# Transformer tower: patch embedding, state-space mixer, causal attention, expert routing

A Trainium2 kernel in raw Bass, and a series of changes to it. Each change is traced through the code, then its result is given.

The kernel keeps one hand-written instruction stream per engine inside a block, and semaphores order the streams. TensorE embeds patches, runs the mixer and projections, and then walks 24 attention steps per batch. Each step issues one pair of logit tiles into PSUM banks 3 to 6; most steps also issue row-maximum slots into banks 0 to 2, and later steps of the last batch issue side beats for normalisation and routing. VectorE reduces the row maxima, splits them into two parts and places them as extra rows 96:104 of `QT`; ScalarE takes the exponentials into `PT`, and bank 7 accumulates the weighted values. DMA queues stack split keys and queries into `KT` and `QT`, and afterwards load gates and tokens for the expert matmuls, which reuse the PSUM banks.

## The inputs

The reference program's inputs, by name, type and shape:

~~~text
x: float32 [4, 64, 128, 64]
L0_tok_W: float32 [64, 1152]
L0_attn_dt: float32 [64, 16]
L0_attn_B_w: float32 [16, 64]
L0_attn_C_w: float32 [64, 16]
L0_attn_conv_w: float32 [64, 1, 4]
L0_attn_conv_b: float32 [64]
L0_attn_in_w: float32 [128, 64]
L0_attn_in_b: float32 [128]
L0_attn_out_w: float32 [64, 64]
L0_attn_out_b: float32 [64]
L0_attn_gamma: float32 [64]
L0_attn_beta: float32 [64]
L0_ffn_ln1_w: float32 [64]
L0_ffn_ln2_w: float32 [64]
L0_ffn_wq: float32 [64, 64]
L0_ffn_wk: float32 [32, 64]
L0_ffn_wv: float32 [32, 64]
L0_ffn_wo: float32 [64, 64]
L0_ffn_router_w: float32 [8, 64]
L0_ffn_w1: float32 [8, 170, 64]
L0_ffn_w2: float32 [8, 64, 170]
L0_ffn_w3: float32 [8, 170, 64]
~~~

## The kernel

This version passes the check below. Parts that the changes do not touch are left out, as marked.

~~~python
from contextlib import ExitStack
import numpy as np
import concourse.bass as bass
from concourse import mybir
ALU = mybir.AluOpType
ACT = mybir.ActivationFunctionType
AX = mybir.AxisListType
F32 = mybir.dt.float32
F32R = mybir.dt.float32r
BF16 = mybir.dt.bfloat16
P = 128
BATCH, CHAN, TIME, VARS = 4, 64, 128, 64
PATCH, STRIDE = 16, 8
NPATCH = TIME // STRIDE
TOK = VARS * NPATCH
PAIRS = BATCH // 2
HALF = TOK // 2
NM = NPATCH // 2
NFREQ = PATCH // 2 + 1
STATE = 16
TAPS = 4
HEADS, KV, HD = 4, 2, 16
SBLK = TOK // P
EXPERTS, HID = 8, 170
EPAIRS = EXPERTS // 2
HTILES = 3
REST = HID - P
CHUNKS = BATCH * 2
NEG = -1e30
PARAMS = [("in_x", 128), ("in_r", 128), ("ssm_dt", 32), ("ssm_B", 32), ("ssm_C", 128), ("out_w", 128),
          ("wq", 128), ("wq_rot", 128), ("wk", 64), ("wk_rot", 64), ("wv", 32), ("wo", 64), ("router", 16),
          ("conv_w", 4), ("conv_b", 1), ("in_b_x", 1), ("in_b_r", 1), ("out_b", 1), ("gamma", 1), ("beta", 1),
          ("ln1", 1), ("ln2", 1),
          ("center", 128), ("chan_mean", 128), ("bn_mean", 128), ("den_sel", 128), ("ident", 128),
          ("ident2", 64), ("pick0", 64), ("pick1", 64), ("expert_id", 8), ("eps5", 1), ("eps6", 1), ("head_rows", 4)]
def param_columns():
    at, out = 0, {}
    for name, width in PARAMS:
        out[name] = (at, width)
        at += width
    return out, at
HEAD_ORDER = [0, 2, 1, 3]
def max_units():
    units = []
    for tb, s0 in [(tb, 0) for tb in range(SBLK)] + [(tb, 4) for tb in range(4, SBLK)]:
        n = min(tb + 1 - s0, 4)
        heads = 4 // n if n < 3 else 1
        for h in range(0, HEADS, heads):
            units.append((tb, s0, n, h, heads))
    return units
def max_slots(units):
    first = sum(u[0] < 4 for u in units)
    slots = [("unit", i) for i in range(len(units))]
    slots.insert(first + 2, ("turn", 0))
    return first, slots + [("turn", 1)]
def prob_groups():
    return [(0, j) for j in range(SBLK // 2)] + [(1, j) for j in range(SBLK)]
def vit_tower(nc, x, tok_W, params_d, dft_d, rope_d, masks_d, w1_d, w3_d, w2_d, out):
    cols, NPARAM = param_columns()
    units, groups = max_units(), prob_groups()
    NU, NG = len(units), len(groups)
    FIRST, slot_list = max_slots(units)
    SLOTS = len(slot_list)
    ready_at = slot_list.index(("turn", 0)) + 1
    UNITS = 2 * PAIRS
    with ExitStack() as ctx:
        def sb(name, shape, dt=F32):
            return ctx.enter_context(nc.sbuf_tensor(name, shape, dt))
        def sem(name):
            return ctx.enter_context(nc.semaphore(name))
        ps = ctx.enter_context(nc.psum_tensor("ps", [P, 8, HALF], F32))
        XSLOT = (NM + 1) * STRIDE * VARS
# ... lines 73 to 77 left out
        H = sb("H", [P, PAIRS, TOK])
# ... lines 79 to 83 left out
        QT = sb("QT", [P, 2, KV, TOK], F32R)
        KT = sb("KT", [P, 2, HEADS, TOK], F32R)
        small = sb("small", [P, 72])
        negmax = sb("negmax", [P, 2, 4, HEADS, 2], F32R)
        w_dram = nc.dram_tensor("routing_weights", [EXPERTS, BATCH * TOK], F32, kind="Internal").ap()
        def par(name, rows=slice(0, P)):
            a, w = cols[name]
            return params[rows, a:a + w]
        def tile(i):
            return work[:, i * TOK:(i + 1) * TOK]
        def cut(t, c):
            return t[:, HALF * c:HALF * (c + 1)]
        xs = [early[:, XSLOT * i:XSLOT * (i + 1)].rearrange("p (m r v) -> p m r v", r=STRIDE, v=VARS) for i in range(3)]
        normed = early[:, 0:2 * TOK].rearrange("p (a t) -> p a t", a=PAIRS)
        V = early[:, 2 * TOK:4 * TOK].rearrange("p (b j g d) -> p b j g d", b=BATCH, j=SBLK, g=KV)
        PT = early[:, 4 * TOK:12 * TOK].rearrange("p (i h t) -> p i h t", i=4, h=HEADS)
# ... lines 100 to 129 left out
        NW = EPAIRS * HTILES * P
# ... lines 131 to 164 left out
        high3 = sem("high3"); split3 = sem("split3"); base_ready = sem("base_ready")
        tok_in = [sem(f"tok_in{b}") for b in range(BATCH)]
        logit_ready = sem("logit_ready"); rdiff = sem("rdiff"); rexp = sem("rexp"); rw_ready = sem("rw_ready")
        wT_ready = sem("wT_ready"); wT_out = sem("wT_out"); w_stored = sem("w_stored")
        moe_w_in = sem("moe_w_in"); w2_in = sem("w2_in"); w_high = sem("w_high"); w_split = sem("w_split")
        gates_in = [[sem(f"gates_in{b}{q}") for q in range(EPAIRS)] for b in range(BATCH)]
        h1_ready = sem("h1_ready"); h3_ready = sem("h3_ready"); silu_ready = sem("silu_ready"); hid_ready = sem("hid_ready")
        hid_used = sem("hid_used"); y2_ready = sem("y2_ready"); gy_ready = sem("gy_ready"); acc_step = sem("acc_step")
        fin_ready = sem("fin_ready"); fin_out = sem("fin_out")
        stored = [sem(f"stored{i}") for i in range(2)]
        dve_step = sem("dve_step"); act_step = sem("act_step"); pool_step = sem("pool_step")
        block = ctx.enter_context(nc.Block())
        rot_items = [("q", 0, 0), ("q", 0, 1), ("k", 0, 0), ("k", 0, 1), ("q", 1, 0), ("q", 1, 1)]
        NB = 2 * NG
        NHALF = NB // 3
        AHEAD = 27
        def slots_until(b, k):
            if k < NHALF:
                start, left = (ready_at, SLOTS - ready_at) if b == 0 else (AHEAD, SLOTS - AHEAD)
                return SLOTS * b + start + min(left, -(-left * (k + 1) // (NHALF - 1)))
            if b == BATCH - 1:
                return SLOTS * BATCH
            return SLOTS * (b + 1) + -(-AHEAD * (k + 1 - NHALF) // (NB - NHALF))
        def slot_bank(b, i):
            return (SLOTS * b + i) % 3
        def beats(p, batches_den):
            return [("den", b, c) for b in batches_den for c in range(2)]
        def tail(p):
            return ([("wo", p, c) for c in range(2)] + [("var", p, c) for c in range(2)]
                    + [("route", p, 0)] + [("pick", p, i) for i in range(5)] + [("turn", p, 0)])
        side_order = beats(0, (0, 1)) + tail(0) + beats(1, (2,)) + beats(1, (3,)) + tail(1)
        NSA = 7 + 11
        attn_at = {}
        for i in range(NSA):
            attn_at.setdefault((BATCH - 1, NHALF + (i * (NB - NHALF)) // NSA), []).append(i)
        moe_when = {"den1": (2, 3, 4), "wo0": (5, 5, 6), "wo1": (7, 7, 8), "var0": (10, 11, 12), "var1": (10, 11, 13),
                    "route0": (15, 15, 16), "pick0": (17, 17, 18), "pick1": (19, 19, 20), "pick2": (21, 21, 22),
                    "pick3": (23, 23, 24), "pick4": (25, 25, 26), "turn0": (28, 29, 29)}
        moe_at = [{}, {}, {}]
        for i in range(NSA, len(side_order)):
            name, _, c = side_order[i]
            for e, n in enumerate(moe_when[name + str(c)]):
                moe_at[e].setdefault(n, []).append(i)
        side_bank, side_before, last_on = [], [], {}
        for i, (name, _, c) in enumerate(side_order):
            if name == "pick":
                side_bank.append(None)
                side_before.append(None)
                continue
            bank = (len(side_bank) % 3) if i < NSA else 7 if name == "turn" else 6 + c
            side_before.append(last_on.get(bank))
            side_bank.append(bank)
            last_on[bank] = i
        def den_index(b, c):
            return 2 * b + c
        def used_after(t):
            m, i = divmod(t, HTILES)
            return 2 * m + 1 + i
        def stack_queries(queue, b):
            p, buf, h0 = b // 2, b % 2, CHAN * (b % 2)
            for grp, part in enumerate((high, high, low)):
                for g in range(KV):
                    src = h0 + 32 * g
                    queue.dma_start(QT[32 * grp:32 * grp + 32, buf, g, :].bitcast(F32),
                                    part[src:src + 32, p, :].bitcast(F32)).then_inc(queries_in[b], 16)
        @block.sync
        def _(sp):
            def load_x(b):
                v = x[b].rearrange("c (m s r) v -> s c m (r v)", s=2, r=STRIDE)
                for s in range(2):
                    rows = slice(CHAN * s, CHAN * (s + 1))
                    sp.dma_start(xs[b % 3][rows, 0:NM].rearrange("p m r v -> p m (r v)"), v[s]).then_inc(x_in[b], 16)
                    sp.dma_start(xs[b % 3][rows, NM],
                                 x[b, :, TIME - 1:TIME, :].broadcast_to([CHAN, STRIDE, VARS])).then_inc(x_in[b], 16)
            for b in range(3):
                load_x(b)
            sp.dma_start(masks[:], masks_d.rearrange("m p s -> p m s")).then_inc(masks_in, 16)
            sp.wait_ge(patches_ready, 1)
            load_x(3)
            sp.wait_ge(cy_ready, UNITS)
            sp.dma_start(cos_t, rope_d[0]).then_inc(rope_in, 16)
            sp.dma_start(sin_t, rope_d[1]).then_inc(rope_in, 16)
            def stack_keys(b):
                p, buf = b // 2, b % 2
                sp.wait_ge(rot_split, 4)
                if b == 0:
                    sp.wait_ge(kt_blank, 1)
                if b >= 2:
                    sp.wait_ge(logits_t, NB * (b - 1))
                for grp, part in enumerate((khigh, klow, khigh)):
                    for h in range(HEADS):
                        src = 64 * p + 32 * (b % 2) + HD * (h // 2)
                        dst = 32 * grp + HD * (h % 2)
                        sp.dma_start(KT[dst:dst + HD, buf, h, :].bitcast(F32),
                                     part[src:src + HD, :].bitcast(F32)).then_inc(keys_in[buf], 16)
            stack_keys(0)
            stack_keys(1)
            sp.wait_ge(v_ready, 2)
            sp.wait_ge(rot_split, len(rot_items))
            for rows in (slice(0, CHAN), slice(CHAN, P)):
                sp.dma_start(w1_raw[rows], w1_d).then_inc(moe_w_in, 16)
                sp.dma_start(w3_raw[rows], w3_d).then_inc(moe_w_in, 16)
            sp.dma_start(w2.rearrange("p q s o -> p (q s o)"), w2_d).then_inc(w2_in, 16)
            for b in (2, 3):
                stack_keys(b)
            for p in range(PAIRS):
                sp.wait_ge(split3, 2 * (p + 1))
                for b in (2 * p, 2 * p + 1):
                    rows = slice(CHAN * (b % 2), CHAN * (b % 2) + CHAN)
                    sp.dma_start(toks[b][0:CHAN].bitcast(F32), part_high[p][rows].bitcast(F32)).then_inc(tok_in[b], 16)
                    sp.dma_start(toks[b][CHAN:P].bitcast(F32), part_low[p][rows].bitcast(F32)).then_inc(tok_in[b], 16)
                sp.wait_ge(wT_out, p + 1)
                for j in range(SBLK):
                    sp.dma_start(w_dram[:, 2 * TOK * p:2 * TOK * (p + 1)].rearrange(
                        "e (b j s) -> j b e s", b=2, j=SBLK)[j], wT[16 * j:16 * (j + 1)]).then_inc(w_stored, 16)
                sp.wait_ge(w_stored, 16 * SBLK * (p + 1))
                for b in (2 * p, 2 * p + 1):
                    if b == 0:
                        sp.wait_ge(pv_done, NG * BATCH - 2)
                    if b == 1:
                        sp.wait_ge(pv_done, NG * BATCH)
                    if b >= 2:
                        sp.wait_ge(gy_ready, 2 * EPAIRS * (b - 1))
                    for e in range(EXPERTS):
                        sp.dma_start(gates[CHAN * (e % 2):CHAN * (e % 2 + 1), b % 2, e // 2, :],
                                     w_dram[e:e + 1, TOK * b:TOK * (b + 1)].broadcast_to([CHAN, TOK])
                                     ).then_inc(gates_in[b][e // 2], 16)
        @block.gpsimd
        def _(pool):
            done = [0]
            def settle(ins):
                done[0] += 1
                ins.then_inc(pool_step, 1)
                pool.wait_ge(pool_step, done[0])
            pool.memset(spec[:], 0.0).then_inc(spec_blank, 1)
            pool.memset(xpad[:, 0:TAPS - 1], 0.0).then_inc(pads_blank, 1)
            pool.wait_ge(weff_ready, 1)
            pool.memset(zeros, 0.0).then_inc(pads_blank, 1)
            pool.wait_ge(pads_blank, 2)
            settle(pool.memset(kt_flat.bitcast(F32), 0.0))
            pool.wait_ge(params_in, 16)
            for h in range(HEADS):
                for buf in range(2):
                    ins = pool.tensor_scalar(KT[96:104, buf, h, :], zeros[96:104], par("head_rows", slice(96, 104))[:, h:h + 1],
                                             None, ALU.add)
            ins.then_inc(kt_blank, 1)
            pool.wait_ge(kt_blank, 1)
            pool.wait_ge(patches_ready, BATCH)
            flatV = V.rearrange("p b j g d -> p (b j g) d")
            settle(pool.memset(flatV[:, :, HD:32], 0.0))
            pool.memset(flatV[:, :, HD:HD + 1], 1.0).then_inc(v_blank, 1)
            for i in range(len(rot_items)):
                pool.wait_ge(rot_taken, 2 * i + 2)
                a, b = cut(prod_cos, i % 2), cut(prod_sin, i % 2)
                pool.tensor_tensor(a, a, b, ALU.add).then_inc(rot_sum, 1)
            pool.wait_ge(rot_split, len(rot_items))
            for b in (2, 3):
                pool.wait_ge(logits_t, NB * (b - 1))
                stack_queries(pool, b)
            def parts_and_base(p):
                for c in range(2):
                    pool.wait_ge(high3, 2 * p + c + 1)
                    pool.tensor_tensor(cut(part_low[p], c), cut(flat, c), cut(part_high[p], c).bitcast(F32),
                                       ALU.subtract).then_inc(split3, 1)
                    h = cut(H[:, p, :], c)
                    pool.tensor_tensor(h, h, cut(mix[:, p, :], c), ALU.add).then_inc(base_ready, 1)
            pool.wait_ge(moe_w_in, 64)
            pool.wait_ge(logits_t, NB * 3)
            pool.wait_ge(keys_in[1], 2 * 12 * 16)
            pool.wait_ge(scores_ready, NU * BATCH)
            pool.tensor_copy(w1_high, w1_raw).then_inc(w_high, 1)
            pool.tensor_copy(w3_high, w3_raw).then_inc(w_high, 1)
# ... lines 337 to 356 left out
        def _(act):
            done = [0]
            def settle(ins):
                done[0] += 1
                ins.then_inc(act_step, 1)
                act.wait_ge(act_step, done[0])
# ... lines 363 to 367 left out
            def patches_out(b):
                act.wait_ge(patches_ready, b + 1)
                dst = H[CHAN * (b % 2):CHAN * (b % 2 + 1), b // 2, :].rearrange("c (v m two) -> c two m v", m=NM, two=2)
                for two in range(2):
                    act.activation(dst[:, two], ps[CHAN * two:CHAN * (two + 1), b, :].rearrange("c (m v) -> c m v", v=VARS),
                                   ACT.Copy).then_inc(h_ready, 1)
            def mixer_norm(p):
                for c in range(2):
# ... lines 376 to 387 left out
            def mixer_decay(p):
                rows = slice(32 * p, 32 * p + 32)
                for c in range(2):
                    act.wait_ge(ssm_ready, 2 * p + c + 1)
                    act.activation(cut(dA, c)[rows], ps[rows, 4 + c, :], ACT.Exp).then_inc(dA_ready, 1)
# ... lines 393 to 422 left out
            def high_part(i):
                kind, p, c = rot_items[i]
                act.wait_ge(rot_sum, i + 1)
                act.activation(cut(high[:, p, :] if kind == "q" else khigh, c), cut(prod_cos, i % 2),
                               ACT.Copy).then_inc(rot_high, 1)
            def place_values(b):
                act.wait_ge(v_ready, b % 2 + 1)
                act.wait_ge(v_blank, 1)
                p = b // 2
                act.activation(V[:, b, :, :, 0:HD].rearrange("p j g d -> p (j g) d"),
                               ps[:, 4 + b % 2, 2 * P * p:2 * P * (p + 1)].rearrange("p (n d) -> p n d", d=HD),
                               ACT.Copy).then_inc(v_placed, 1)
            for i in range(4):
                high_part(i)
# ... lines 437 to 443 left out
            def side(i):
                name, a, c = side_order[i]
                bank = side_bank[i]
                if name == "den":
                    n = den_index(a, c)
                    act.wait_ge(den_ready, n + 1)
                    if n >= 2:
                        act.wait_ge(attn_ready, n - 1)
                    settle(act.activation(cut(rden, n % 2), ps[:, bank, :], ACT.Ln))
                    act.activation(cut(rden, n % 2), cut(rden, n % 2), ACT.Exp, scale=-1.0).then_inc(rden_ready, 1)
                elif name == "var":
                    act.wait_ge(var3_ready, 2 * a + c + 1)
                    settle(act.activation(cut(inv3, c), ps[:, bank, :], ACT.Ln, bias=par("eps6")))
                    act.activation(cut(inv3, c), cut(inv3, c), ACT.Exp, scale=-0.5).then_inc(inv3_ready, 1)
                elif name == "pick" and c == 0:
                    act.wait_ge(rdiff, a + 1)
                    act.activation(rt[1], rt[1], ACT.Exp).then_inc(rexp, 1)
                elif name == "turn":
                    act.wait_ge(wT_ready, a + 1)
                    if a:
                        act.wait_ge(w_stored, 16 * SBLK * a)
                    act.activation(wT, ps[:, bank, 0:P], ACT.Copy).then_inc(wT_out, 1)
            def output_half(b, half):
                act.wait_ge(pv_done, NG * b + (NG if half else SBLK // 2))
                act.activation(cut(attn_o[b], half), ps[:, 7, :], ACT.Copy).then_inc(o_out, 1)
            for b in range(BATCH):
                for gi, (half, j) in enumerate(groups):
                    w = HALF * (half + 1) - max(HALF * half, P * j)
                    G = NG * b + gi
                    if G >= 4:
                        act.wait_ge(pv_done, G - 3)
                    for g in range(KV):
                        n = 2 * G + g
                        bank = 3 + 2 * (n % 2)
                        act.wait_ge(logits_t, n + 1)
                        act.activation(PT[:, G % 4, 2 * g:2 * g + 2, 0:w], ps[:, bank:bank + 2, 0:w], ACT.Exp,
                                       scale=float(HD) ** -0.5).then_inc(probs_ready, 1)
                        for i in attn_at.get((b, 2 * gi + g), []):
                            side(i)
                    if b and gi == 1:
                        output_half(b - 1, 1)
                    if gi == SBLK // 2 + 1:
                        output_half(b, 0)
            output_half(BATCH - 1, 1)
            def rows_out(k):
                act.wait_ge(fin_ready, k + 1)
                if k >= 2:
                    act.wait_ge(stored[k % 2], 16 * (k // 2))
                act.activation(final[:, k % 2], ps[:, 6, 0:256].rearrange("p (b o) -> p b o", b=4),
                               ACT.Copy).then_inc(fin_out, 1)
                act.wait_ge(fin_out, k + 1)
                act.dma_start(out[k // 2, HALF * (k % 2):HALF * (k % 2 + 1), :].rearrange("(b s) o -> s b o", b=4),
                              final[:, k % 2]).then_inc(stored[k % 2], 16)
            act.wait_ge(pv_done, NG * BATCH)
            per_chunk = EPAIRS * HTILES
            for n in range(CHUNKS * per_chunk):
# ... lines 500 to 502 left out
                act.activation(silu1[:, n % 4, :], ps[:, n % 2, :], ACT.Silu).then_inc(silu_ready, 1)
                if n > per_chunk and n % per_chunk == 9:
                    rows_out(n // per_chunk - 1)
                if n in moe_at[1]:
# ... lines 507 to 514 left out
        def _(dve):
            done = [0]
            def settle(ins):
                done[0] += 1
                ins.then_inc(dve_step, 1)
                dve.wait_ge(dve_step, done[0])
# ... lines 521 to 589 left out
            for u in range(UNITS):
                m, h = cut(mix[:, u // 2, :], u % 2), cut(H[:, u // 2, :], u % 2)
                settle(dve.tensor_scalar(m, m, negmean, bnscale, ALU.add, ALU.mult))
                dve.scalar_tensor_tensor(h, m, par("beta"), h, ALU.add, ALU.add).then_inc(h2_ready, 1)
            dve.wait_ge(patches_ready, BATCH)
            for u in range(UNITS):
                m = cut(ms[u // 2], u % 2)
                dve.wait_ge(s2_ready, u + 1)
                dve.tensor_tensor(m, m, ps[:, 4 + u, :], ALU.mult).then_inc(ms_ready, 1)
                settle(dve.tensor_tensor(cut(normed[:, u // 2, :], u % 2), ps[:, u, :], cut(inv2[u // 2], u % 2), ALU.mult))
            for u in range(UNITS):
                dve.wait_ge(r_ready, u + 1)
                dve.scalar_tensor_tensor(cut(hr[u // 2], u % 2), cut(normed[:, u // 2, :], u % 2), par("ln1"),
                                         cut(ms[u // 2], u % 2), ALU.mult, ALU.mult).then_inc(hr_ready, 1)
            dve.wait_ge(rope_in, 32)
            dve.wait_ge(kt_blank, 1)
            def rotate(i):
                kind, p, c = rot_items[i]
                u = 2 * p + c
                dve.wait_ge(rot_ready, i + 1)
                dve.tensor_tensor(cut(prod_cos, i % 2), ps[:, u, :], cut(cos_t, c), ALU.mult).then_inc(rot_taken, 1)
                dve.tensor_tensor(cut(prod_sin, i % 2), ps[:, 4 + u, :], cut(sin_t, c), ALU.mult).then_inc(rot_taken, 1)
            def low_part(i):
                kind, p, c = rot_items[i]
                hi, lo = (high[:, p, :], low[:, p, :]) if kind == "q" else (khigh, klow)
                dve.wait_ge(rot_high, i + 1)
                dve.tensor_tensor(cut(lo, c), cut(prod_cos, i % 2), cut(hi, c).bitcast(F32),
                                  ALU.subtract).then_inc(rot_split, 1)
            for i in range(len(rot_items) + 1):
                if i < len(rot_items):
                    if i >= 2:
                        dve.wait_ge(rot_split, i - 1)
# ... lines 622 to 624 left out
            def find_max(b, i):
                tb, s0, ns, h, nh = units[i]
                dve.wait_ge(scores_ready, NU * b + i + 1)
                if b and i == 0:
                    dve.wait_ge(negmax_ready, 4 * b)
                src = ps[:, slot_bank(b, slot_list.index(("unit", i))), 0:nh * ns * P].rearrange("p (h s) -> p h s", h=nh)
                dst = maxima[:, tb // 4, h:h + nh, tb % 4] if s0 == 0 else maxima_far[:, h:h + nh, tb - 4]
                dve.tensor_reduce(dst, src, AX.X, ALU.max).then_inc(maxed, 1)
            def split_max(b, half):
                dve.wait_ge(maxed, NU * b + (NU if half else FIRST))
                if half:
                    settle(dve.tensor_tensor(maxima[:, 1], maxima[:, 1], maxima_far, ALU.max))
                if b:
                    dve.wait_ge(max_turned, 2 * b - 1 + half)
                parts = negmax[:, half].rearrange("p j h part -> p part h j")
                dve.tensor_scalar(parts[:, 0], maxima[:, half], -1.0, None, ALU.mult).then_inc(negmax_ready, 1)
                dve.wait_ge(negmax_ready, 4 * b + 2 * half + 1)
                dve.scalar_tensor_tensor(parts[:, 1], maxima[:, half], -1.0, parts[:, 0].bitcast(F32),
                                         ALU.mult, ALU.subtract).then_inc(negmax_ready, 1)
            def place_max(b, half):
                dve.wait_ge(max_turned, 2 * b + half + 1)
                if b >= 2:
                    dve.wait_ge(logits_t, NB * (b - 1))
                bank = slot_bank(b, slot_list.index(("turn", half)))
                for g in range(KV):
                    dve.tensor_copy(cut(QT[96:104, b % 2, g, :], half), ps[96:104, bank, :]).then_inc(maxima_placed, 1)
            def bcast(col):
                return col.rearrange("p (n e) -> p n e", e=1).broadcast_to([P, 16, EXPERTS])
            ident8 = par("expert_id").rearrange("p (n e) -> p n e", n=1).broadcast_to([P, 16, EXPERTS])
            def side(i):
                name, p, c = side_order[i]
                bank = side_bank[i]
                if name == "den":
                    n = den_index(p, c)
                    dve.wait_ge(rden_ready, n + 1)
                    dve.wait_ge(o_out, 2 * p + c + 1)
                    if n >= 4:
                        dve.wait_ge(wo_ready, c + 1)
                    dve.tensor_tensor(attn_n[:, n % 4, :], cut(attn_o[p], c), cut(rden, n % 2), ALU.mult).then_inc(attn_ready, 1)
                elif name == "wo":
                    x1 = cut(mix[:, p, :], c)
                    dve.wait_ge(wo_ready, 2 * p + c + 1)
                    dve.tensor_tensor(x1, ps[:, bank, :], cut(normed[:, p, :], c), ALU.add).then_inc(x1_ready, 1)
                    dve.wait_ge(x1_ready, 2 * p + c + 1)
                    if p:
                        dve.wait_ge(flat_ready, c + 1)
                    dve.tensor_tensor(cut(sq3, c), x1, x1, ALU.mult).then_inc(sq3_ready, 1)
                elif name == "var":
                    x1 = cut(mix[:, p, :], c)
                    dve.wait_ge(inv3_ready, 2 * p + c + 1)
                    if p:
                        dve.wait_ge(logit_ready, 1)
                        dve.wait_ge(split3, c + 1)
                    dve.scalar_tensor_tensor(cut(flat, c), x1, par("ln2"), cut(inv3, c), ALU.mult, ALU.mult).then_inc(flat_ready, 1)
                    dve.wait_ge(flat_ready, 2 * p + c + 1)
                    dve.tensor_copy(cut(part_high[p], c), cut(flat, c)).then_inc(high3, 1)
                elif name == "route":
                    lg = ps[:, bank, 0:P].rearrange("p (n e) -> p n e", e=EXPERTS)
                    dve.wait_ge(logit_ready, p + 1)
                    if p:
                        dve.wait_ge(wT_ready, p)
                    settle(dve.tensor_reduce(r_m, lg, AX.X, ALU.max))
                    dve.tensor_tensor(rt[1], lg, bcast(r_m), ALU.subtract).then_inc(rdiff, 1)
                elif name == "pick" and c == 0:
                    dve.wait_ge(rexp, p + 1)
                    settle(dve.tensor_reduce(r_den, rt[1], AX.X, ALU.add))
                    settle(dve.reciprocal(r_den, r_den))
                    settle(dve.tensor_tensor(rt[0], rt[1], bcast(r_den), ALU.mult))
                elif name == "pick" and c == 1:
                    settle(dve.tensor_reduce(r_m, rt[0], AX.X, ALU.max))
                    settle(dve.tensor_tensor(rt[2], rt[0], bcast(r_m), ALU.is_equal))
                    settle(dve.tensor_tensor(rt[2], rt[2], ident8, ALU.mult))
                    settle(dve.tensor_reduce(r_min, rt[2], AX.X, ALU.min))
                elif name == "pick" and c == 2:
                    settle(dve.tensor_tensor(rt[3], ident8, bcast(r_min), ALU.is_equal))
                    settle(dve.scalar_tensor_tensor(rt[4], rt[3], -2.0, rt[0], ALU.mult, ALU.add))
                    settle(dve.tensor_reduce(r_m2, rt[4], AX.X, ALU.max))
                    settle(dve.tensor_tensor(rt[5], rt[4], bcast(r_m2), ALU.is_equal))
                elif name == "pick" and c == 3:
                    settle(dve.tensor_tensor(rt[5], rt[5], ident8, ALU.mult))
                    settle(dve.tensor_reduce(r_min, rt[5], AX.X, ALU.min))
                    settle(dve.tensor_tensor(rt[2], ident8, bcast(r_min), ALU.is_equal))
                elif name == "pick":
                    settle(dve.tensor_tensor(rt[3], rt[3], rt[2], ALU.add))
                    settle(dve.scalar_tensor_tensor(r_den, r_m, 1e-9, r_m2, ALU.add, ALU.add))
                    settle(dve.reciprocal(r_den, r_den))
                    settle(dve.tensor_tensor(rt[3], rt[3], rt[0], ALU.mult))
                    dve.tensor_tensor(rt[6], rt[3], bcast(r_den), ALU.mult).then_inc(rw_ready, 1)
            for b in range(BATCH):
                for kind, i in slot_list:
                    if kind == "turn":
                        place_max(b, i)
                    else:
                        find_max(b, i)
                        if i in (FIRST - 1, NU - 1):
                            split_max(b, 0 if i < FIRST else 1)
            for k in range(NB):
                for i in attn_at.get((BATCH - 1, k), []):
                    side(i)
            def scale_y(m):
                k, q = divmod(m, EPAIRS)
                b = k // 2
                dve.wait_ge(y2_ready, m + 1)
                if k % 2 == 0:
                    dve.wait_ge(gates_in[b][q], 32)
                if m >= 2:
                    kk, qq = divmod(m - 2, EPAIRS)
                    dve.wait_ge(acc_step, 3 * kk + max(qq, 1))
                dve.tensor_tensor(gated_y[:, m % 2, :], ps[:, 4 + m % 2, :],
                                  gates[:, b % 2, q, HALF * (k % 2):HALF * (k % 2 + 1)], ALU.mult).then_inc(gy_ready, 1)
# ... lines 735 to 748 left out
        def _(pe):
# ... lines 750 to 754 left out
            def patches(b, steps=range(STRIDE)):
                pe.wait_ge(x_in[b], 64)
                pe.wait_ge(weff_placed, 8)
                xb = xs[b % 3]
                for r in steps:
                    first, last = r == 0, r == STRIDE - 1
                    pe.matmul(ps[0:CHAN, b, :], spec[:, 0, r, :], xb[:, 0:NM, r, :], start=first, stop=last)
                    pe.matmul(ps[CHAN:P, b, :], spec[:, 1, r, :], xb[:, 0:NM, r, :], start=first, stop=False)
                    mm = pe.matmul(ps[CHAN:P, b, :], spec[:, 2, r, :], xb[:, 1:NM + 1, r, :], start=False, stop=last)
                if last:
                    mm.then_inc(patches_ready, 1)
            def one(bank, lhsT, rhs, rows=slice(0, P)):
                return pe.matmul(ps[rows, bank, :], lhsT, rhs, start=True, stop=True)
# ... lines 768 to 844 left out
            pe.wait_ge(masks_in, 16)
            pe.wait_ge(rot_taken, 2 * len(rot_items))
            ident_b, mask_ts, mask_st = masks[:, 0, :], masks[:, 1, :], masks[:, 2, :]
            def max_slot(slot):
                b, at = divmod(slot, SLOTS)
                bank = slot_bank(b, at)
                kind, i = slot_list[at]
                if slot >= 3:
                    last_b, last_at = divmod(slot - 3, SLOTS)
                    last_kind, last_i = slot_list[last_at]
                    if last_kind == "turn":
                        pe.wait_ge(maxima_placed, 4 * last_b + 2 * last_i + 2)
                    else:
                        pe.wait_ge(maxed, NU * last_b + last_i + 1)
                if kind == "turn":
                    pe.wait_ge(negmax_ready, 4 * b + 2 * i + 2)
                    for j in range(4):
                        mm = pe.matmul(ps[96:104, bank, P * j:P * (j + 1)],
                                       negmax[:, i, j].rearrange("p h part -> p (h part)").bitcast(F32), par("ident"),
                                       start=True, stop=True)
                    mm.then_inc(max_turned, 1)
                    return
                if i == 0:
                    pe.wait_ge(keys_in[b % 2], 16 * 12 * (b // 2 + 1))
                    pe.wait_ge(queries_in[b], 16 * 3 * KV)
                tb, s0, ns, h0, nh = units[i]
                for n in range(nh):
# ... lines 872 to 879 left out
                mm.then_inc(scores_ready, 1)
            def prob_unit(b, gi, g):
                half, j = groups[gi]
                n = 2 * (NG * b + gi) + g
# ... lines 884 to 887 left out
                if g == 0 and j == 0:
                    pe.wait_ge(maxima_placed, 4 * b + 2 * half + 2)
                if n >= 2:
                    pe.wait_ge(probs_ready, n - 1)
                diag = t0 == P * j
                for a in range(2):
                    mm = pe.matmul(ps[:, bank + a, 0:t1 - t0], KT[0:104, b % 2, 2 * g + a, P * j:P * (j + 1)],
                                   QT[0:104, b % 2, g, t0:t1], start=True, stop=not diag)
                    if diag:
                        mm = pe.matmul(ps[:, bank + a, 0:P], ident_b, mask_st, start=False, stop=True)
                mm.then_inc(logits_t, 1)
            def pv_group(G):
                b, gi = divmod(G, NG)
                half, j = groups[gi]
                t0, t1 = max(HALF * half, P * j), HALF * (half + 1)
                pe.wait_ge(probs_ready, 2 * G + 2)
                if j == 0 and G:
                    pe.wait_ge(o_out, 2 * b + half)
                for h in range(HEADS):
                    mm = pe.matmul(ps[32 * h:32 * h + 32, 7, t0 - HALF * half:HALF], V[:, b, j, h // 2, :],
                                   PT[:, G % 4, h, 0:t1 - t0], start=(j == 0), stop=(j == (SBLK - 1 if half else SBLK // 2 - 1)))
                mm.then_inc(pv_done, 1)
            def side_free(i):
                if side_before[i] is None:
                    if i < NSA:
                        pe.wait_ge(maxed, NU * BATCH)
                        pe.wait_ge(maxima_placed, 4 * BATCH)
                    return
                name, p, c = side_order[side_before[i]]
                if name == "den":
                    pe.wait_ge(rden_ready, den_index(p, c) + 1)
                elif name == "wo":
                    pe.wait_ge(x1_ready, 2 * p + c + 1)
# ... lines 921 to 924 left out
                elif name == "turn":
                    pe.wait_ge(wT_out, p + 1)
            def side(i):
                name, p, c = side_order[i]
                bank = side_bank[i]
                if name == "pick":
                    return
                side_free(i)
                if name == "den":
                    pe.wait_ge(o_out, 2 * p + c + 1)
                    one(bank, par("den_sel"), cut(attn_o[p], c)).then_inc(den_ready, 1)
                elif name == "wo":
                    for half in range(2):
                        n = den_index(2 * p + half, c)
                        pe.wait_ge(attn_ready, n + 1)
                        mm = one(bank, par("wo"), attn_n[:, n % 4, :], slice(CHAN * half, CHAN * (half + 1)))
                    mm.then_inc(wo_ready, 1)
                elif name == "var":
                    pe.wait_ge(sq3_ready, 2 * p + c + 1)
                    one(bank, par("chan_mean"), cut(sq3, c)).then_inc(var3_ready, 1)
                elif name == "route":
                    pe.wait_ge(flat_ready, 2 * p + 2)
                    for j in range(SBLK):
                        mm = pe.matmul(ps[:, bank, 16 * j:16 * (j + 1)], flat[:, P * j:P * (j + 1)], par("router"),
                                       start=True, stop=True)
                    mm.then_inc(logit_ready, 1)
                elif name == "turn":
                    pe.wait_ge(rw_ready, p + 1)
                    pe.transpose(ps[:, bank, 0:P], rt[6].rearrange("p n e -> p (n e)"), par("ident")).then_inc(wT_ready, 1)
# ... lines 954 to 957 left out
            for b in range(BATCH):
                for gi in range(NG):
                    for g in range(KV):
                        k = 2 * gi + g
                        prob_unit(b, gi, g)
                        while at < slots_until(b, k):
                            max_slot(at)
                            at += 1
                        for i in attn_at.get((b, k), []):
                            side(i)
                    G = NG * b + gi
                    if G:
                        pv_group(G - 1)
            pv_group(NG * BATCH - 1)
            pe.wait_ge(w_split, 3)
            pe.wait_ge(w2_in, 16)
            pe.wait_ge(wT_out, 1)
            pe.wait_ge(rden_ready, 7)
            w1h, w1l, w3h = (w.rearrange("p (q i c) -> p q i c", q=EPAIRS, i=HTILES) for w in (w1_high, w1_low, w3_high))
            w3l = [w.rearrange("p (q i c) -> p q i c", q=EPAIRS // 2, i=HTILES) for w in w3_low]
            def up(n):
                m, i = divmod(n, HTILES)
                k, q = divmod(m, EPAIRS)
                if i == 0 and q == 0 and k % 2 == 0:
                    pe.wait_ge(tok_in[k // 2], 32)
                tk = cut(toks[k // 2], k % 2)
                if n >= 2:
                    pe.wait_ge(silu_ready, n - 1)
                pe.matmul(ps[:, n % 2, :], w1h[:, q, i, :], tk, start=True, stop=False)
                pe.matmul(ps[:, n % 2, :], w1l[:, q, i, :], tk, start=False, stop=True).then_inc(h1_ready, 1)
                if n >= 2:
                    pe.wait_ge(hid_ready, n - 1)
                pe.matmul(ps[:, 2 + n % 2, :], w3h[:, q, i, :], tk, start=True, stop=False)
                pe.matmul(ps[:, 2 + n % 2, :], w3l[q // 2][:, q % 2, i, :], tk, start=False, stop=True).then_inc(h3_ready, 1)
            def down(t, i, odd, start, stop):
                m = t // HTILES
                rows = slice(CHAN, P) if odd else slice(0, CHAN)
                return pe.matmul(ps[rows, 4 + m % 2, :], w2[:, m % EPAIRS, i + odd, :], hid[:, t % 4, :], start=start, stop=stop)
# ... lines 996 to 1039 left out
def _pair_diag(m):
    r, c = m.shape
    z = np.zeros((2 * r, 2 * c), np.float32)
    z[:r, :c] = m
    z[r:, c:] = m
    return z
def _constants():
# ... lines 1047 to 1054 left out
    rope = np.stack([np.tile(np.cos(emb).T, (P // HD, 1)), np.tile(sign * np.sin(emb).T, (P // HD, 1))])
# ... lines 1056 to 1065 left out
    return {"head_rows": head_rows, "dft": dft, "rope": rope, "masks": masks, "center": np.eye(P) - chan_mean, "chan_mean": chan_mean,
            "bn_mean": np.tile(eye64, (2, 2)) / (BATCH * TOK), "den_sel": den_sel, "ident": np.eye(P),
            "ident2": np.tile(eye64, (2, 1)),
            "pick0": np.eye(P)[:, :CHAN], "pick1": np.eye(P)[:, CHAN:], "expert_id": np.tile(np.arange(EXPERTS) - float(EXPERTS), (P, 1)),
            "eps5": np.full((P, 1), 1e-5), "eps6": np.full((P, 1), 1e-6)}
def kernel(**inputs):
# ... lines 1072 to 1079 left out
    def put(name, value):
        at, w = cols[name]
        block[:value.shape[0], at:at + w] = value
    def twice(v):
        v = v.reshape(CHAN, -1)
        return np.concatenate([v, v], 0)
# ... lines 1086 to 1113 left out
    def hidden(w):
        t = np.zeros((CHAN, EPAIRS, HTILES * P), np.float32)
        for e in range(EXPERTS):
            t[:, e // 2, HID * (e % 2):HID * (e % 2 + 1)] = w[e].T
        return t.reshape(CHAN, -1)
# ... lines 1119 to 1134 left out
    for name, v in arrays.items():
        v = np.ascontiguousarray(v)
        feed[f"in_{name}"] = v
        args.append(nc.dram_tensor(f"in_{name}", v.shape, _mybir.dt.from_np(v.dtype), kind="ExternalInput").ap())
    args.append(nc.dram_tensor("out_0", (BATCH, TOK, CHAN), F32, kind="ExternalOutput").ap())
# ... lines 1140 to 1143 left out
~~~

## The check

Each version is built for the chip and then run in the instruction-level simulator with its race detector on. The run must end, and the outputs must be finite and agree with the reference within bounds. A version can fail by a data race (a PSUM bank conflict among them), a semaphore race, a deadlock, NaN or inf, wrong values, a read of memory that it has not written, or a refusal by the build. The simulator fills memory that was never written with NaN and refuses most reads of bytes that still belong to an earlier tile.

## Change 1, to the kernel above

~~~diff
--- before.py
+++ after.py
@@ -181,7 +181,9 @@
         def slots_until(b, k):
             if k < NHALF:
                 start, left = (ready_at, SLOTS - ready_at) if b == 0 else (AHEAD, SLOTS - AHEAD)
-                return SLOTS * b + start + min(left, -(-left * (k + 1) // (NHALF - 1)))
+                if k < NHALF - 2:
+                    return SLOTS * b + start + -(-(left - 1) * (k + 1) // (NHALF - 2))
+                return SLOTS * (b + 1)
             if b == BATCH - 1:
                 return SLOTS * BATCH
             return SLOTS * (b + 1) + -(-AHEAD * (k + 1 - NHALF) // (NB - NHALF))
~~~

The change respaces slots_until for the first NHALF steps, so that each batch's units are all issued by step NHALF - 3 and its last slot, ("turn", 1), goes alone in the next step. Two things are to be checked: whether every wait in max_slot can be met by work that does not need a later PE instruction, and whether maxima_placed reaches prob_unit's second-half count in time.

`max_units()` gives 38 units, so there are 40 slots, with `("turn", 0)` at 13 and `("turn", 1)` at 39. For b > 0 the first seven steps still end at 29, 31, 33, 35, 37, 39 and 40. Batch 0 now ends them at 19, 23, 27, 31, 35, 39 and 40. Slot order is untouched. VectorE walks `slot_list` in that same order. `find_max` needs the scores of its own slot, and `split_max(b, 1)` follows unit 37 in slot 38, which precedes the turn in step 6. `place_max` needs its own turn and, for b >= 2, the logits of batch b-2, all issued before. Every wait in `max_slot`, on slot - 3, on `negmax_ready`, or on `keys_in` and `queries_in`, whose refills for b >= 2 also wait on the logits of batch b-2, therefore rests on earlier PE work.

`prob_unit` reaches the second half at gi = 4, g = 0, which is step 8, and waits for 4b + 4. `place_max` adds KV = 2 per half, so that count is complete once slot 39 is placed. The turn is issued in step 6 and its placement needs nothing from steps 7 or 8. The count arrives.

Verdict: it passes the check.

Result: the version passed the check.

## Change 2, on top of change 1

~~~diff
--- before.py
+++ after.py
@@ -189,16 +189,23 @@
             return SLOTS * (b + 1) + -(-AHEAD * (k + 1 - NHALF) // (NB - NHALF))
         def slot_bank(b, i):
             return (SLOTS * b + i) % 3
-        def beats(p, batches_den):
-            return [("den", b, c) for b in batches_den for c in range(2)]
-        def tail(p):
-            return ([("wo", p, c) for c in range(2)] + [("var", p, c) for c in range(2)]
-                    + [("route", p, 0)] + [("pick", p, i) for i in range(5)] + [("turn", p, 0)])
-        side_order = beats(0, (0, 1)) + tail(0) + beats(1, (2,)) + beats(1, (3,)) + tail(1)
-        NSA = 7 + 11
+        place_at = {}
+        for b in range(BATCH):
+            for half in range(2):
+                slot = SLOTS * b + slot_list.index(("turn", half))
+                n = 0 if slot < ready_at else next(n for n in range(BATCH * NB) if slots_until(*divmod(n, NB)) > slot) + 1
+                place_at[n] = (b, half)
+        side_attn = [("den", 0, 0, 7), ("den", 0, 1, 8), ("den", 1, 0, 8), ("den", 1, 1, 9), ("wo", 0, 0, 11),
+                     ("wo", 0, 1, 12), ("var", 0, 0, 13), ("var", 0, 1, 14), ("den", 2, 0, 15), ("route", 0, 0, 17),
+                     ("pick", 0, 0, 18), ("den", 2, 1, 18), ("pick", 0, 1, 19), ("pick", 0, 2, 20), ("den", 3, 0, 20),
+                     ("pick", 0, 3, 21), ("pick", 0, 4, 22), ("turn", 0, 0, 23)]
+        side_moe = [("den", 3, 1), ("wo", 1, 0), ("wo", 1, 1), ("var", 1, 0), ("var", 1, 1), ("route", 1, 0),
+                    ("pick", 1, 0), ("pick", 1, 1), ("pick", 1, 2), ("pick", 1, 3), ("pick", 1, 4), ("turn", 1, 0)]
+        side_order = [beat[:3] for beat in side_attn] + side_moe
+        NSA = len(side_attn)
         attn_at = {}
-        for i in range(NSA):
-            attn_at.setdefault((BATCH - 1, NHALF + (i * (NB - NHALF)) // NSA), []).append(i)
+        for i, beat in enumerate(side_attn):
+            attn_at.setdefault((BATCH - 1, beat[3]), []).append(i)
         moe_when = {"den1": (2, 3, 4), "wo0": (5, 5, 6), "wo1": (7, 7, 8), "var0": (10, 11, 12), "var1": (10, 11, 13),
                     "route0": (15, 15, 16), "pick0": (17, 17, 18), "pick1": (19, 19, 20), "pick2": (21, 21, 22),
                     "pick3": (23, 23, 24), "pick4": (25, 25, 26), "turn0": (28, 29, 29)}
@@ -260,6 +267,7 @@
                         sp.dma_start(KT[dst:dst + HD, buf, h, :].bitcast(F32),
                                      part[src:src + HD, :].bitcast(F32)).then_inc(keys_in[buf], 16)
             stack_keys(0)
+            stack_queries(sp, 1)
             stack_keys(1)
             sp.wait_ge(v_ready, 2)
             sp.wait_ge(rot_split, len(rot_items))
~~~

The change gives the side beats an explicit interleaved order with fixed attention steps, computes a place_at table, and adds stack_queries(sp, 1) between the two stack_keys calls. Two things are to be checked: whether QT buffer 1 and queries_in[1] receive exactly the transfers PE's wait counts, without unordered writers, and whether the waits of side and side_free hold in the new order on all three engines.

`stack_queries` issues three groups times KV = 2, six transfers of 16 each, and PE waits for `16 * 3 * KV` = 96. The printed Pool loop serves `(2, 3)` and SP had no call. The version it starts from still gets past batch 1's wait, so another engine's queue already delivers those six. The new call writes the same `QT[32 * grp:32 * grp + 32, buf, g, :]` in buffer 1. SP has by then waited on `patches_ready`, `cy_ready`, `rot_split` and `kt_blank`, none of which counts a transfer into `QT`. The Trainium skill's DMA page leaves only a waited completion semaphore to order two DMAs. `queries_in[1]` now ends at 192, and 96 can consist of duplicates while other rows have not landed, so equal bytes do not help on a chip.

The 18 attention beats run at steps 7 to 23 without going back, in index order on all three engines. `wo` at index 4 needs `attn_ready` 3 from index 2, and `den` of batch 2 at index 8 needs `wo_ready` 1 from index 4. Those waits hold, and `side_before` names only earlier indices. The two writers of `QT` buffer 1 race.

Verdict: it fails with a data race.

Result: the version failed with a data race.

~~~text
RaceCondition: Single-core race (core 0)
WRITE(QT) without proper synchronization with prior op WRITE(QT) that updates queries_in1 to 16, but this WRITE only waited on queries_in1 >= 0. Both are SDMA packets (numbered per (queue, engine) ring, over the whole run, in the order their producers registered them): prior is packets on HWDGE queue of Activation (qActDynamicHW) engines 0,1,2,3,4,5,6,7,8,9,10,11,12,13,14,15 (#9 on engine 0); current is packets on HWDGE queue of SP (qSPDynamicHW) engines 0,1,2,3,4,5,6,7,8,9,10,11,12,13,14,15 (#31 on engine 0): different DMA queues, and nothing but a waited semaphore orders packets across queue [cut]
[cut]
~~~

## Change 3, to the kernel above

~~~diff
--- before.py
+++ after.py
@@ -971,8 +971,6 @@
             pv_group(NG * BATCH - 1)
             pe.wait_ge(w_split, 3)
             pe.wait_ge(w2_in, 16)
-            pe.wait_ge(wT_out, 1)
-            pe.wait_ge(rden_ready, 7)
             w1h, w1l, w3h = (w.rearrange("p (q i c) -> p q i c", q=EPAIRS, i=HTILES) for w in (w1_high, w1_low, w3_high))
             w3l = [w.rearrange("p (q i c) -> p q i c", q=EPAIRS // 2, i=HTILES) for w in w3_low]
             def up(n):
~~~

The change removes PE's waits on wT_out and rden_ready between the last pv_group and the expert matmuls. Two things are to be checked: whether ScalarE's Ln reads of the last den banks are ordered before up writes PSUM banks 0 to 3, and whether its copy of the turn bank into wT is ordered before that bank's next matmul.

Index 17 of `side_order` is `("den", 3, 0)`, at step 8 + 15 = 23, in bank 17 % 3 = 2. In that step ScalarE first takes the Exp for n = 95, then runs `side(17)`: Ln reads bank 2, and a second Exp raises `rden_ready` to 7. PE's final `pv_group` waits for `probs_ready` 96, which the Exp before that Ln supplies. No ScalarE line from there to `output_half` raises `w_split` or `w2_in`; SP raises `w2_in`, and the printed Pool lines that start the split of the expert weights wait for nothing from ScalarE's beats. `tok_in[0]` follows `split3` 2, which comes from the var beats at indices 6 and 7. The dens in banks 0 and 1 belong to steps 21 and 22, so their Ln reads precede the Exp for n = 95. `up(0)` writes bank 0 and then `ps[:, 2 + n % 2, :]`, bank 2, with nothing ordering it after the Ln. By the Trainium skill's PSUM page a TensorE write against a ScalarE read there is a collision.

The turn at index 14 also used bank 2. Index 17's `side_before` is 14, so `side_free` already waited for `wT_out` 1. That place holds; bank 2 under the den at index 17 does not.

Verdict: it fails with a data race.

Result: the version failed with a data race.

~~~text
PsumBankConflict: PSUM bank conflict (core 0): PE WRITE(ps) and the earlier Activation READ(ps) both use PSUM bank 2, partitions 0-31, and nothing orders them: the earlier instruction is Activation instruction #203 and engine PE is only synchronized with Activation instructions through #202. Two engines may not access one 2048-byte PSUM bank within the same 32-partition quadrant at the same time, reads included and whether or not their bytes overlap (here partitions 0-127 on Activation and 0-127 on PE): the bank is one single-ported RAM per partition and the hardware does not arbitrate. On trn2 the NEFF runs to completion and NRT reports TRAINIUM_NC_ERROR_TYPE_PSUM_COLLISION (NRT_EXEC_COMPLETED_WITH_ERR, code 1004), a colliding read can return corrupted data and a colliding Activation or DVE write is mostly dropped; measured for every pairing of a PE write, an Activation read or write and a DVE read or write in one block, clean across quadrants and across banks. Order the two with a semaphore wait, or put them on different banks. (neuron-cc's scheduler fences such pairs, in a pass concourse does not run; Tile serializes the accesses to each PSUM bank.)
[cut]
~~~

## Change 4, on top of change 1

~~~diff
--- before.py
+++ after.py
@@ -189,16 +189,23 @@
             return SLOTS * (b + 1) + -(-AHEAD * (k + 1 - NHALF) // (NB - NHALF))
         def slot_bank(b, i):
             return (SLOTS * b + i) % 3
-        def beats(p, batches_den):
-            return [("den", b, c) for b in batches_den for c in range(2)]
-        def tail(p):
-            return ([("wo", p, c) for c in range(2)] + [("var", p, c) for c in range(2)]
-                    + [("route", p, 0)] + [("pick", p, i) for i in range(5)] + [("turn", p, 0)])
-        side_order = beats(0, (0, 1)) + tail(0) + beats(1, (2,)) + beats(1, (3,)) + tail(1)
-        NSA = 7 + 11
+        place_at = {}
+        for b in range(BATCH):
+            for half in range(2):
+                slot = SLOTS * b + slot_list.index(("turn", half))
+                n = 0 if slot < ready_at else next(n for n in range(BATCH * NB) if slots_until(*divmod(n, NB)) > slot) + 1
+                place_at[n] = (b, half)
+        side_attn = [("den", 0, 0, 7), ("den", 0, 1, 8), ("den", 1, 0, 8), ("den", 1, 1, 9), ("wo", 0, 0, 11),
+                     ("wo", 0, 1, 12), ("var", 0, 0, 13), ("var", 0, 1, 14), ("den", 2, 0, 15), ("route", 0, 0, 17),
+                     ("pick", 0, 0, 18), ("den", 2, 1, 18), ("pick", 0, 1, 19), ("pick", 0, 2, 20), ("den", 3, 0, 20),
+                     ("pick", 0, 3, 21), ("pick", 0, 4, 22), ("turn", 0, 0, 23)]
+        side_moe = [("den", 3, 1), ("wo", 1, 0), ("wo", 1, 1), ("var", 1, 0), ("var", 1, 1), ("route", 1, 0),
+                    ("pick", 1, 0), ("pick", 1, 1), ("pick", 1, 2), ("pick", 1, 3), ("pick", 1, 4), ("turn", 1, 0)]
+        side_order = [beat[:3] for beat in side_attn] + side_moe
+        NSA = len(side_attn)
         attn_at = {}
-        for i in range(NSA):
-            attn_at.setdefault((BATCH - 1, NHALF + (i * (NB - NHALF)) // NSA), []).append(i)
+        for i, beat in enumerate(side_attn):
+            attn_at.setdefault((BATCH - 1, beat[3]), []).append(i)
         moe_when = {"den1": (2, 3, 4), "wo0": (5, 5, 6), "wo1": (7, 7, 8), "var0": (10, 11, 12), "var1": (10, 11, 13),
                     "route0": (15, 15, 16), "pick0": (17, 17, 18), "pick1": (19, 19, 20), "pick2": (21, 21, 22),
                     "pick3": (23, 23, 24), "pick4": (25, 25, 26), "turn0": (28, 29, 29)}
@@ -468,6 +475,15 @@
             def output_half(b, half):
                 act.wait_ge(pv_done, NG * b + (NG if half else SBLK // 2))
                 act.activation(cut(attn_o[b], half), ps[:, 7, :], ACT.Copy).then_inc(o_out, 1)
+            def place_max(b, half):
+                act.wait_ge(max_turned, 2 * b + half + 1)
+                if b >= 2:
+                    act.wait_ge(logits_t, NB * (b - 1))
+                bank = slot_bank(b, slot_list.index(("turn", half)))
+                for g in range(KV):
+                    act.activation(cut(QT[96:104, b % 2, g, :], half), ps[96:104, bank, :],
+                                   ACT.Copy).then_inc(maxima_placed, 1)
+            place_max(0, 0)
             for b in range(BATCH):
                 for gi, (half, j) in enumerate(groups):
                     w = HALF * (half + 1) - max(HALF * half, P * j)
@@ -480,12 +496,14 @@
                         act.wait_ge(logits_t, n + 1)
                         act.activation(PT[:, G % 4, 2 * g:2 * g + 2, 0:w], ps[:, bank:bank + 2, 0:w], ACT.Exp,
                                        scale=float(HD) ** -0.5).then_inc(probs_ready, 1)
+                        if n in place_at and n:
+                            place_max(*place_at[n])
                         for i in attn_at.get((b, 2 * gi + g), []):
                             side(i)
-                    if b and gi == 1:
-                        output_half(b - 1, 1)
-                    if gi == SBLK // 2 + 1:
-                        output_half(b, 0)
+                        if b and gi == 1 and g == 0:
+                            output_half(b - 1, 1)
+                        if gi == SBLK // 2 + 1 and g == 0:
+                            output_half(b, 0)
             output_half(BATCH - 1, 1)
             def rows_out(k):
                 act.wait_ge(fin_ready, k + 1)
@@ -643,13 +661,6 @@
                 dve.wait_ge(negmax_ready, 4 * b + 2 * half + 1)
                 dve.scalar_tensor_tensor(parts[:, 1], maxima[:, half], -1.0, parts[:, 0].bitcast(F32),
                                          ALU.mult, ALU.subtract).then_inc(negmax_ready, 1)
-            def place_max(b, half):
-                dve.wait_ge(max_turned, 2 * b + half + 1)
-                if b >= 2:
-                    dve.wait_ge(logits_t, NB * (b - 1))
-                bank = slot_bank(b, slot_list.index(("turn", half)))
-                for g in range(KV):
-                    dve.tensor_copy(cut(QT[96:104, b % 2, g, :], half), ps[96:104, bank, :]).then_inc(maxima_placed, 1)
             def bcast(col):
                 return col.rearrange("p (n e) -> p n e", e=1).broadcast_to([P, 16, EXPERTS])
             ident8 = par("expert_id").rearrange("p (n e) -> p n e", n=1).broadcast_to([P, 16, EXPERTS])
@@ -714,9 +725,7 @@
                     dve.tensor_tensor(rt[6], rt[3], bcast(r_den), ALU.mult).then_inc(rw_ready, 1)
             for b in range(BATCH):
                 for kind, i in slot_list:
-                    if kind == "turn":
-                        place_max(b, i)
-                    else:
+                    if kind == "unit":
                         find_max(b, i)
                         if i in (FIRST - 1, NU - 1):
                             split_max(b, 0 if i < FIRST else 1)
~~~

The change moves place_max from VectorE to ScalarE at steps given by place_at, lists the side beats explicitly, and calls output_half after g == 0. Two things are to be checked: whether PE can always issue the logits ScalarE needs before place_max without itself waiting on that maxima_placed, and whether the reordered side beats and output_half calls satisfy each other's waits.

The turns sit in slots 40b + 13 and 40b + 39. For b > 0 `slots_until` passes the first at step 15 of the batch before; it passes the second at step 6. With 0 for slot 13, `place_at` has keys 0, 7, 16, 31, 40, 55, 64 and 79, each but 0 one step after its turn. Key 0 is served ahead of the loop. At the others ScalarE has just taken Exp n, whose logits PE issues at the top of that step; the turn precedes them. PE needs a step-6 placement in `prob_unit` at step 8 and in slot 40b + 42 at step 9. In batch 3 `side_free` needs 16 at step 7, after that step's logits, and ScalarE places before its own beat. A step-15 placement is needed by slot + 3 at step 17. No wait precedes the logits it depends on.

The beats keep one index order on all engines and look only backwards: `wo` at index 4 needs dens 0 and 2, and the turn at 17 needs pick 4 at 16. `output_half` at step 2 needs `pv_done` 12b, issued at the end of gi = 0; at step 10 it needs 12b + 4, issued at the end of gi = 4. PE's `pv_group` waits on `o_out` come at the ends of gi = 1 and 5.

Verdict: it passes the check.

Result: the version passed the check.

## Change 5, on top of change 4

~~~diff
--- before.py
+++ after.py
@@ -181,9 +181,7 @@
         def slots_until(b, k):
             if k < NHALF:
                 start, left = (ready_at, SLOTS - ready_at) if b == 0 else (AHEAD, SLOTS - AHEAD)
-                if k < NHALF - 2:
-                    return SLOTS * b + start + -(-(left - 1) * (k + 1) // (NHALF - 2))
-                return SLOTS * (b + 1)
+                return SLOTS * b + start + min(left, -(-left * (k + 1) // (NHALF - 1)))
             if b == BATCH - 1:
                 return SLOTS * BATCH
             return SLOTS * (b + 1) + -(-AHEAD * (k + 1 - NHALF) // (NB - NHALF))
~~~

The change puts back the evenly spaced slots_until formula for the first NHALF steps, while place_max stays on ScalarE. Two things are to be checked: whether place_at, recomputed from that formula, puts each place_max before the prob_unit that waits on its maxima_placed, and whether max_slot never waits on a placement whose preceding logits_t PE has yet to issue.

Batch 0's first seven steps now end at slots 18, 22, 26, 29, 33, 37 and 40. For b > 0 `left` is 13, and the ends 29, 31, 33, 35, 37, 39 and 40 equal those of the version it starts from. Slot 39 is still first passed at step 6, so `place_at` keeps 0, 7, 16, 31, 40, 55, 64 and 79. Half 1 is placed after the Exp of step 7, and `prob_unit` asks for 4b + 4 at step 8. Half 0 of a later batch is placed at step 16 of the batch before.

`max_slot` waits on a placement three slots after each turn but the last. Slot 16 falls in step 0, after `prob_unit` has itself waited for 2, which ScalarE supplies before its loop from `max_turned` 1. Step 8 ends at slot 42, so slot 42 is issued in step 9; its placement needs `logits_t` 8, from step 7. Slot 56 is issued in step 17; its placement needs `logits_t` 17, from step 16. Step 6 of batch 0 issues slots 37, 38 and 39 together, and the turn's `negmax_ready` 4 comes from VectorE, which waits on no placement. Each wait rests on issued work.

Verdict: it passes the check.

Result: the version passed the check.
